# A change to a kernel

A Trainium2 kernel in Tile. Each change is traced through the code before it is run; then its result is given, and at the end why.

## The inputs

From the reference program:

~~~python
kernel_name = 'mk_gps_d1_gnn_r16_367c94'
~~~

The reference program's inputs, by name, type and shape:

~~~text
x: float32 [6250, 256]
src: int32 [100000]
dst: int32 [100000]
edge_weight: float32 [100000]
L0_gnn_W: float32 [256, 256]
L0_gnn_b: float32 [256]
L0_gnn_gamma: float32 [256]
L0_gnn_beta: float32 [256]
L0_mix_Wq: float32 [256, 256]
L0_mix_Wkv: float32 [512, 256]
L0_mix_Wproj: float32 [256, 256]
L0_mix_bproj: float32 [256]
L0_ffn_gate_w: float32 [256, 16]
L0_ffn_gate_b: float32 [16]
L0_ffn_w1: float32 [16, 256, 512]
L0_ffn_b1: float32 [16, 512]
L0_ffn_w2: float32 [16, 512, 256]
L0_ffn_b2: float32 [16, 256]
L0_ffn_gamma: float32 [256]
L0_ffn_beta: float32 [256]
~~~

## The kernel

This version passes the check below. Parts that the changes do not touch are left out, as marked.

~~~python
import heapq
from contextlib import ExitStack
import concourse.bass as bass
import concourse.tile as tile
from concourse import mybir
from concourse._compat import with_exitstack
from concourse.bass import IndirectOffsetOnAxis
from concourse.masks import make_identity
F32 = mybir.dt.float32
BF = mybir.dt.bfloat16
I32 = mybir.dt.int32
I16 = mybir.dt.int16
AF = mybir.ActivationFunctionType
OP = mybir.AluOpType
AX = mybir.AxisListType
P = 128
N = 6250
D = 256
NT = (N + P - 1) // P
NFULL = N // P
GRP = 4
NG = (NT + GRP - 1) // GRP
HEAD = 32
EPS = 1e-5
E_ALL = 100000
EP = 125
EC = E_ALL // EP
BLK = 256
NB = (E_ALL + NT * (BLK - 1)) // BLK
NCOL = NB * BLK // P
DEGC = 8
NE = 16
F = 512
FJ = F // P
KB = (2 * N + NE * (BLK - 1)) // BLK
WROW = 2 * F + FJ * D + FJ + D
def rows(t):
    return min(P, N - t * P)
def bucket(nc, pool, psum, key, n_buckets, n_blocks, pos, blk_of, ones, before):
    v = nc.vector
    p, n = key.shape
    cnt = pool.tile([p, n_buckets], F32, name="cnt")
    one_b = pool.tile([p, n], BF, name="one_b")
    v.memset(one_b, 1.0)
    v.memset(pos, 1.0)
    for t in range(n_buckets):
        hit = pool.tile([p, n], BF, name="hit", bufs=3)
        v.tensor_scalar(hit, key, float(t), None, op0=OP.is_equal, op1=OP.add,
                        accum_out=cnt[:, t:t + 1])
    tot = psum.tile([p, 64], F32, name="tot")
    nc.tensor.matmul(tot[:, :n_buckets], ones[:p, :p], cnt, start=True, stop=True)
    pre = psum.tile([p, 64], F32, name="pre")
    nc.tensor.matmul(pre[:, :n_buckets], before[:p, :p], cnt, start=True, stop=True)
    nblk_i = pool.tile([p, n_buckets], I32, name="nblk_i")
    v.tensor_scalar(nblk_i, tot[:, :n_buckets], float(BLK - 1), None, op0=OP.add)
    v.tensor_scalar(nblk_i, nblk_i, 8, None, op0=OP.logical_shift_right)
    nblk = pool.tile([p, n_buckets], F32, name="nblk")
    v.tensor_copy(nblk, nblk_i)
    first = pool.tile([p, n_buckets], F32, name="first")
    v.tensor_tensor_scan(first, ones[:p, :n_buckets], nblk, 0.0, op0=OP.mult, op1=OP.add)
    v.tensor_sub(first, first, nblk)
    base = pool.tile([p, n_buckets], F32, name="base")
    v.scalar_tensor_tensor(base, first, float(BLK), pre[:, :n_buckets], op0=OP.mult, op1=OP.add)
    for t in range(n_buckets):
        hit = pool.tile([p, n], BF, name="hit", bufs=3)
        v.tensor_scalar(hit, key, float(t), None, op0=OP.is_equal)
        run = pool.tile([p, n], F32, name="run", bufs=2)
        v.tensor_tensor_scan(run, one_b, hit, base[:, t:t + 1], op0=OP.mult, op1=OP.add)
        v.copy_predicated(pos, hit.bitcast(I16), run)
    iota_b = pool.tile([p, n_blocks], F32, name="iota_b")
# ... lines 71 to 75 left out
CPR = 8
EW = CPR * P
ER = (E_ALL + EW - 1) // EW
NCH = (E_ALL + P - 1) // P
NCA = ER * CPR
PADC = E_ALL - (ER - 1) * EW
NWIN = NCH // CPR + 2
HI = P // 16
HB = 168
NB3 = 2 * D
LAG = 6
SETS = ((8, 14, 20, 27, 34, 40), (NT,))
USUAL = [2 * 40 + 10, 2 * (NT - 40) + 10]
MOST = [(2 * n * P + NE * (P - 1)) // P for n in (40, NT - 40)]
WA = 2 * F
def group_of(c):
    return (c + CPR // 2) // CPR
def load_rows(eng, t, a):
    n = (ER - 2) * EW
    eng.dma_start(t[:ER - 2, :], a[:n].rearrange("(p c) -> p c", p=ER - 2))
    eng.dma_start(t[ER - 2:ER - 1, :], a[n:n + EW].rearrange("(p c) -> p c", p=1))
    eng.dma_start(t[ER - 1:ER, :PADC], a[n + EW:].rearrange("(p c) -> p c", p=1))
class Weave:
    def __init__(self):
        self.steps, self.count = [], 0
    def add(self, at, piece):
        heapq.heappush(self.steps, (at, self.count, piece))
        self.count += 1
    def run(self, slot):
        while self.steps and self.steps[0][0] <= slot:
            at, n, piece = heapq.heappop(self.steps)
            wait = next(piece, None)
            if wait is not None:
                heapq.heappush(self.steps, (slot + wait, n, piece))
@with_exitstack
def gps_layer(ctx: ExitStack, tc: tile.TileContext, x, src, dst, ew, **rest):
    nc = tc.nc
    v = nc.vector
    top = ctx.enter_context(tc.tile_pool(name="top", bufs=1))
    X = top.tile([P, NT, D], F32, name="X")
    rows3 = top.tile([P, 3, EW], F32, name="rows3")
    loc_e, src_e, ew_e = rows3[:ER, 0, :], rows3[:ER, 1, :].bitcast(I32), rows3[:ER, 2, :]
    flag = top.tile([1, 1], I32, name="flag")
    with tc.tile_pool(name="chk", bufs=1) as cp, \
            tc.tile_pool(name="chk_ps", bufs=1, space=bass.MemoryType.PSUM) as cps:
        dst_e = cp.tile([ER, EW], I32, name="dst_e")
# ... lines 122 to 131 left out
        lo = cp.tile([ER, CPR], F32, name="lo")
        nc.gpsimd.iota(lo, pattern=[[P // 2, 2], [0, CPR // 2]], base=-(P // 2), channel_multiplier=P // 2,
                       allow_small_or_imprecise_dtypes=True)
# ... lines 135 to 137 left out
        ends = cp.tile([ER, 2], F32, name="ends")
        v.tensor_reduce(ends[:, 0:1], loc_e, axis=AX.X, op=OP.max)
        v.tensor_reduce(ends[:, 1:2], loc_e, axis=AX.X, op=OP.min)
        outside = cp.tile([ER, 2], F32, name="outside")
        v.tensor_scalar(outside[:, 0:1], ends[:, 0:1], float(P), None, op0=OP.is_ge)
        v.tensor_scalar(outside[:, 1:2], ends[:, 1:2], 0.0, None, op0=OP.is_lt)
        one = cp.tile([ER, 1], F32, name="one")
        v.memset(one, 1.0)
        n_out = cps.tile([1, 2], F32, name="n_out")
        nc.tensor.matmul(n_out, one, outside, start=True, stop=True)
        tot = cp.tile([1, 1], F32, name="tot")
        v.tensor_reduce(tot, n_out, axis=AX.X, op=OP.add)
        v.tensor_scalar(flag, tot, 0.0, None, op0=OP.is_equal)
    ok = nc.values_load(flag[0:1, 0:1], min_val=0, max_val=1,
                        skip_runtime_bounds_check_because="a comparison's result")
    with tc.If(ok) as cmp:
# ... lines 154 to 156 left out
def by_hand(tc):
    return tc.manual_schedule(engines={mybir.EngineType.PE, mybir.EngineType.DVE, mybir.EngineType.Activation,
                                       mybir.EngineType.SP})
@with_exitstack
def windowed_layer(ctx: ExitStack, tc: tile.TileContext, X, rows3, W, b, gamma, beta, wqT, wkvT, wprojT, bproj,
# ... lines 162 to 164 left out
    act = nc.scalar.activation
    loc_e, src_e, ew_e = rows3[:ER, 0, :], rows3[:ER, 1, :].bitcast(I32), rows3[:ER, 2, :]
    def bcast(ap, n):
        return bass.AP(tensor=ap.tensor, offset=ap.offset, ap=[[0, P], [1, n]])
    keep = ctx.enter_context(tc.tile_pool(name="w_keep", bufs=1))
    dram = ctx.enter_context(tc.tile_pool(name="w_dram", bufs=1, space=bass.MemoryType.DRAM))
    hs = dram.tile([N, D], F32, name="w_hs")
    xslots = [dram.tile([m * P, D], F32, name=f"w_xslots{i}") for i, m in enumerate(MOST)]
    yslots = [dram.tile([m * P, D], F32, name=f"w_yslots{i}") for i, m in enumerate(MOST)]
    hand = ctx.enter_context(ExitStack())
    hand.enter_context(by_hand(tc))
    def one(shape, name, dt=F32):
        return keep.tile(shape, dt, name=name)
    ident = one([P, P], "ident")
    make_identity(nc, ident)
    iota_row = one([P, P], "iota_row")
    nc.gpsimd.iota(iota_row, pattern=[[1, P]], base=0, channel_multiplier=0,
                   allow_small_or_imprecise_dtypes=True)
    iota_g = one([P, 2, P], "iota_g")
    nc.gpsimd.iota(iota_g[:, 0, :], pattern=[[-P // 2, 2], [1, P // 2]], base=P // 2, channel_multiplier=0,
                   allow_small_or_imprecise_dtypes=True)
    nc.gpsimd.iota(iota_g[:, 1, :], pattern=[[1, P]], base=0, channel_multiplier=0,
                   allow_small_or_imprecise_dtypes=True)
    iota_p = one([P, 1], "iota_p")
    nc.gpsimd.iota(iota_p, pattern=[[0, 1]], base=0, channel_multiplier=1,
                   allow_small_or_imprecise_dtypes=True)
    zero_b = one([P, 512], "zero_b", BF)
    v.memset(zero_b, 0.0)
    ones = one([P, P], "ones")
    v.memset(ones, 1.0)
    before = one([P, P], "before")
    v.tensor_scalar(before, iota_row, iota_p, None, op0=OP.is_gt)
    tok = one([P, NT], "tok")
    nc.gpsimd.iota(tok, pattern=[[P, NT]], base=0, channel_multiplier=1,
                   allow_small_or_imprecise_dtypes=True)
    v.tensor_scalar(tok, tok, float(N), 64.0, op0=OP.is_ge, op1=OP.mult)
    eps_t = one([P, 1], "eps_t")
    v.memset(eps_t, EPS)
# ... lines 203 to 226 left out
    def stats(pool, mv, src_tile):
        r = src_tile.shape[0]
        st = pool.tile([P, 6], F32, name="bnst", bufs=4)
        v.bn_stats(st[:r], src_tile)
        v.bn_aggr(mv, st[:r])
    def inv_std(pool, rs, var):
        sd = pool.tile([P, rs.shape[1]], F32, name="sd", bufs=2)
        p = rs.shape[0]
        act(sd[:p], var, AF.Sqrt, bias=eps_t[:p], scale=1.0)
        v.reciprocal(rs, sd[:p])
    def minus_mean(nm, mv, rs):
        v.scalar_tensor_tensor(nm, mv[:, :, 0], -1.0, rs, op0=OP.mult, op1=OP.mult)
    msg = ctx.enter_context(ExitStack())
    wp = msg.enter_context(tc.tile_pool(name="w_wts", bufs=1))
    def weight(ap, n, name, home=None):
        w = wp.tile([P, 2, n], F32, name=name) if home is None else home
        nc.sync.dma_start(w, ap.rearrange("(k p) n -> p k n", p=P))
        return w
    early = wp.tile([P, 2 * WROW], F32, name="early")
    used = [0]
    def part(*shape):
        n = 1
        for d in shape:
            n *= d
        a = early[:, used[0]:used[0] + n]
        used[0] += n
        if len(shape) == 2:
            a = a.rearrange("p (a b) -> p a b", a=shape[0])
        return a
# ... lines 256 to 260 left out
    par = wp.tile([P, 2, D], F32, name="par")
    for i, a in enumerate((gamma, beta)):
        nc.sync.dma_start(par[:, i, :], bcast(a, D))
    gb = wp.tile([P, NE], F32, name="gb")
    nc.sync.dma_start(gb, bcast(gate_b, NE))
    with tc.tile_pool(name="deg", bufs=1) as sp, \
            tc.tile_pool(name="deg_ps", bufs=1, space=bass.MemoryType.PSUM) as sps:
        spread = sp.tile([16, 8, P], F32, name="spread")
# ... lines 269 to 271 left out
        rowf = sp.tile([1, NB3], F32, name="rowf")
        nc.scalar.dma_start(rowf[:, :D], b.rearrange("(p c) -> p c", p=1))
        nc.scalar.dma_start(rowf[:, D:2 * D], bproj.rearrange("(p c) -> p c", p=1))
        row3 = sp.tile([1, 3, NB3], BF, name="row3")
        loc_i = sp.tile([P, NCA], I16, name="loc_i")
        def columns(rows_e, outs):
            for h in range(2):
                tp = sps.tile([P, CPR // 2, ER], F32, name="tpe", bufs=2)
                for j in range(CPR // 2):
                    c0 = (h * CPR // 2 + j) * P
                    nc.tensor.transpose(tp[:, j, :], rows_e[:, c0:c0 + P], ident[:ER, :ER])
                for o, copy in outs:
                    copy(o.rearrange("e (p j) -> e j p", j=CPR)[:, h * CPR // 2:(h + 1) * CPR // 2, :], tp)
        columns(loc_e, [(loc_i, v.tensor_copy), (loc_t, nc.scalar.copy)])
        columns(ew_e, [(w_t, nc.scalar.copy)])
        lo_i = sp.tile([P, NCA], I16, name="lo_i")
        hi_i = sp.tile([P, NCA], I16, name="hi_i")
        v.tensor_scalar(lo_i, loc_i, 15, None, op0=OP.bitwise_and)
        v.tensor_scalar(hi_i, loc_i, 4, None, op0=OP.logical_shift_right)
        lo_b = sp.tile([P, NCA], BF, name="lo_b")
        hi_b = sp.tile([P, NCA], BF, name="hi_b")
        v.tensor_copy(lo_b, lo_i)
        v.tensor_copy(hi_b, hi_i)
        def thirds(o, a):
            left = sp.tile([P, NCA], F32, name="left", bufs=2)[:a.shape[0], :a.shape[1]]
            v.tensor_copy(o[:, 0, :], a)
            v.tensor_sub(left, a, o[:, 0, :])
            v.tensor_copy(o[:, 1, :], left)
            v.tensor_sub(left, left, o[:, 1, :])
            v.tensor_copy(o[:, 2, :], left)
        w3 = sp.tile([P, 3, NCA], BF, name="w3")
        thirds(w3, w_t)
        deg = sps.tile([16, 3, 512], F32, name="deg")
        for i in range(3):
            nc.tensor.matmul(deg[:, i, :3 * HB], zero_b[:, :16], zero_b[:, :3 * HB], start=True, stop=False)
        C = NCA // 4
        for c0 in range(0, NCA, C):
            lo1 = sp.tile([P, 16, C], BF, name="lo1", bufs=2)
            for i in range(16):
                v.tensor_scalar(lo1[:, i, :], lo_b[:, c0:c0 + C], float(i), None, op0=OP.is_equal)
            hw = sp.tile([P, HI, 3, C], BF, name="hw", bufs=2)
# ... lines 313 to 326 left out
            if c0 == 0:
                sf = sp.tile([ER, EW], F32, name="sf")
# ... lines 329 to 333 left out
        for t in range(NT):
            r = rows(t)
            halves.append(sp.tile([P, 6], F32, name="bnst", bufs=4))
# ... lines 337 to 344 left out
        deg16 = sp.tile([16, 3, HB], F32, name="deg16")
# ... lines 346 to 348 left out
        dps = sps.tile([P, NT], F32, name="dps")
# ... lines 350 to 352 left out
        sdeg = sp.tile([P, NT], F32, name="sdeg")
# ... lines 354 to 357 left out
    sums = msg.enter_context(tc.tile_pool(name="w_sums", bufs=1))
    AGG = sums.tile([P, NT, D], F32, name="AGG")
    TG = 7
# ... lines 361 to 372 left out
    mp = msg.enter_context(tc.tile_pool(name="w_msg", bufs=4))
    aps = msg.enter_context(tc.tile_pool(name="acc_ps", bufs=2, space=bass.MemoryType.PSUM))
    ps = msg.enter_context(tc.tile_pool(name="mix_ps", bufs=6, space=bass.MemoryType.PSUM))
    def bank(name):
        return ps.tile([P, 512], F32, name=name, tag="bank")
    def transposes(dst_ps, src_tile):
        r = src_tile.shape[0]
        for k in range(2):
            nc.tensor.transpose(dst_ps[:, k, :r], src_tile[:, k * P:(k + 1) * P], ident[:r, :r])
# ... lines 382 to 386 left out
    XA = 5
# ... lines 388 to 391 left out
    M = wp.tile([P, 2, D], F32, name="M")
    ksum = wp.tile([P, D], F32, name="ksum")
    kx = []
    def elu1(q, e, a):
        r = a.shape[0]
        act(e[:r], a, AF.Exp)
        act(q[:r], a, AF.Relu)
        v.scalar_tensor_tensor(q[:r], e[:r], 1.0, q[:r], op0=OP.min, op1=OP.add)
    def attend(t):
# ... lines 401 to 406 left out
        xnT = mp.tile([P, 2, P], F32, name="xnT", bufs=2)
# ... lines 408 to 412 left out
        kf = mp.tile([P, D], F32, name="q", bufs=3)
        elu1(kf, mp.tile([P, D], F32, name="e", bufs=2), kp[:r, :D])
# ... lines 415 to 450 left out
    def add_bias(a, o):
        r, n = a.shape
        nc.tensor.matmul(a, ones3[:, :r], bias3[:, o:o + n], start=False, stop=True)
    def residual(ts_):
        n = len(ts_)
        mv = mp.tile([P, n, 2], F32, name="mv", bufs=3)
        rs = mp.tile([P, n], F32, name="rs", bufs=3)
        v.memset(mv, 1.0)
        R = [rows(t) for t in ts_]
        xn, xgT, q, h, qT, y, yT = [], [], [], [], [], [], []
        for i, t in enumerate(ts_):
            r = R[i]
            xn.append(mp.tile([P, D], F32, name="xn", bufs=5))
# ... lines 464 to 466 left out
        for i, t in enumerate(ts_):
# ... lines 468 to 472 left out
            xgT.append(mp.tile([P, 4, P], F32, name="xgT", bufs=3))
# ... lines 474 to 476 left out
        for i, t in enumerate(ts_):
# ... lines 478 to 481 left out
            q.append(mp.tile([P, D], F32, name="q", bufs=3))
            elu1(q[i], mp.tile([P, D], F32, name="e", bufs=2), qh[:r, :D])
# ... lines 484 to 487 left out
            h.append(mp.tile([P, D], F32, name="h", bufs=5))
# ... lines 489 to 491 left out
            qk = mp.tile([P, D], F32, name="qk", bufs=1)
            v.tensor_mul(qk[:r], q[i][:r], ksum[:r])
            den = mp.tile([P, 8], F32, name="den", bufs=2)
# ... lines 495 to 501 left out
        for i, t in enumerate(ts_):
# ... lines 503 to 505 left out
            qT.append(mp.tile([P, 2, P], F32, name="qT", bufs=4))
# ... lines 507 to 529 left out
        for i, t in enumerate(ts_):
            r = R[i]
            y.append(mp.tile([P, D], F32, name="y2", bufs=2))
# ... lines 533 to 535 left out
        for i, t in enumerate(ts_):
# ... lines 537 to 539 left out
            yT.append(mp.tile([P, 2, P], F32, name="yT", bufs=2))
# ... lines 541 to 550 left out
    def own_terms():
        for t in range(NT):
            r = rows(t)
            nc.scalar.mul(AGG[:r, t, :], AGG[:r, t, :], dinv[:r, t:t + 1])
            yield 3
    def state(name):
        s = {"fill": one([P, NE], f"fill_{name}"), "had": one([P, NE], f"had_{name}"),
             "open": one([P, NE], f"open_{name}"), "next": one([P, 1], f"next_{name}"),
             "queue": one([P, 1], f"queue_{name}"), "code": one([P, 1], f"code_{name}"),
             "last": one([P, 1], f"last_{name}"),
             "rows": one([1, 2, P], f"rows_{name}", I32)}
        for a in ("fill", "had", "open", "next", "queue", "code", "last"):
            v.memset(s[a], 0.0)
        return s
    states = [state(f"s{z}") for z in range(len(SETS))]
    def top2(a, b):
        n = b - a
        full = [P, n, NE]
        lg = logits[:, a:b, :]
        ie = iota_row[:, None, :NE].to_broadcast(full)
        key = mp.tile([P, n, 2], F32, name="key", bufs=1)
        best = mp.tile([P, n, 2], F32, name="best", bufs=1)
        hit = mp.tile(full, F32, name="top_hit", bufs=1)
        for k in range(2):
            v.tensor_reduce(best[:, :, k], lg, axis=AX.X, op=OP.max)
            v.tensor_tensor(hit, lg, best[:, :, k:k + 1].to_broadcast(full), op=OP.is_lt)
            yield 1
            v.scalar_tensor_tensor(hit, hit, float(NE), ie, op0=OP.mult, op1=OP.add)
            v.tensor_reduce(key[:, :, k], hit, axis=AX.X, op=OP.min)
            yield 1
            if k == 0:
# ... lines 582 to 586 left out
    def small(name, n=NE, dt=F32):
        return mp.tile([P, n], dt, name=name, bufs=1)
    def listed(s, ps_row, lo, hi, most):
        code = mp.tile([1, P], I32, name="code_i", bufs=1)[:, lo:hi]
        v.tensor_tensor(code, ps_row[0:1, lo:hi], iota_row[0:1, lo:hi], op=OP.add)
        part_i = mp.tile([1, P], I32, name="part_i", bufs=1)[:, lo:hi]
        v.tensor_scalar(part_i, code, 255, None, op0=OP.bitwise_and)
        v.tensor_scalar(s["rows"][:, 0, lo:hi], part_i, float(most - 1), float(P), op0=OP.min, op1=OP.mult)
        v.tensor_scalar(part_i, code, 8, None, op0=OP.logical_shift_right)
        v.tensor_scalar(s["rows"][:, 1, lo:hi], part_i, float(NE - 1), float(P), op0=OP.min, op1=OP.mult)
    def route(z, a, b, lo, hi, flush):
# ... lines 598 to 600 left out
        def each(c):
            return c[:, :, None].to_broadcast(big)
        key = (yield from top2(a, b)).rearrange("p t k -> p (t k)")
        hits = mp.tile(big, BF, name="hits", bufs=1)
        v.tensor_tensor(hits, key[:, None, :].to_broadcast(big),
                        iota_row[:, :NE, None].to_broadcast(big), op=OP.is_equal)
        cnt = small("cnt")
        v.tensor_reduce(cnt, hits, axis=AX.X, op=OP.add)
        yield 1
        tots = bank("tots")
        nc.tensor.matmul(tots[:, :NE], ones, cnt, start=True, stop=True)
        nc.tensor.matmul(tots[:, NE:2 * NE], before, cnt, start=True, stop=True)
        run = mp.tile(big, F32, name="run", bufs=1)
        v.tensor_tensor_scan(run.rearrange("p e i -> p (e i)"), ones[:, 0:1].to_broadcast([P, NE * n2]),
                             hits.rearrange("p e i -> p (e i)"), 0.0, op0=OP.mult, op1=OP.add)
        upto = small("upto")
        v.tensor_tensor_scan(upto, ones[:, :NE], cnt, 0.0, op0=OP.mult, op1=OP.add)
        v.tensor_sub(upto, upto, cnt)
        yield 1
        tot_i = small("tot_i", dt=I32)
        v.tensor_tensor(tot_i, tots[:, :NE], s["fill"], op=OP.add)
        whole_i = small("whole_i", dt=I32)
        v.tensor_scalar(whole_i, tot_i, 7, None, op0=OP.logical_shift_right)
        whole = small("whole")
# ... lines 625 to 630 left out
        v.tensor_tensor(new, whole, some, op=OP.add)
# ... lines 632 to 637 left out
        v.tensor_tensor_scan(start, ones[:, :NE], done, s["queue"], op0=OP.mult, op1=OP.add)
        v.tensor_copy(s["next"], upto_new[:, NE - 1:])
        v.tensor_copy(s["queue"], start[:, NE - 1:])
# ... lines 641 to 645 left out
        v.scalar_tensor_tensor(base, s["fill"], -1.0, tots[:, NE:2 * NE], op0=OP.add, op1=OP.add)
# ... lines 647 to 652 left out
        v.tensor_scalar(jump, jump, float(P), None, op0=OP.mult)
        v.tensor_scalar(bound, bound, float(P), None, op0=OP.mult)
        yield 1
        v.tensor_tensor(run, run, each(base), op=OP.add)
        over = mp.tile(big, F32, name="over", bufs=1)
        v.tensor_tensor(over, run, each(bound), op=OP.is_ge)
        v.tensor_tensor(over, over, each(jump), op=OP.mult)
        yield 1
        v.tensor_tensor(run, run, over, op=OP.add)
        v.tensor_tensor(run, run, hits, op=OP.mult)
# ... lines 663 to 666 left out
        begin = mp.tile([P, NE, 2], F32, name="begin", bufs=1)
        d = mp.tile([P, NE * 2 + 1], F32, name="d", bufs=1)
# ... lines 669 to 672 left out
        v.tensor_copy(d[:, 0:1], s["last"])
        v.scalar_tensor_tensor(d2[:, :, 0], iota_row[:, :NE], 256.0, s["open"], op0=OP.mult, op1=OP.add)
        v.scalar_tensor_tensor(d2[:, :, 1], iota_row[:, :NE], 256.0, first, op0=OP.mult, op1=OP.add)
        v.tensor_tensor(d2, d2, begin, op=OP.subtract)
        yield 1
        v.tensor_copy(s["last"], d[:, 2 * NE:])
        step = small("step", 2 * NE)
        v.tensor_sub(step, d[:, 1:], d[:, :2 * NE])
        v.scalar_tensor_tensor(step, begin.rearrange("p e i -> p (e i)"), iota_p, step, op0=OP.is_le, op1=OP.mult)
        add = small("add", 1)
        v.tensor_reduce(add, step, axis=AX.X, op=OP.add)
        v.tensor_tensor(s["code"], s["code"], add, op=OP.add)
        if not flush:
            v.tensor_copy(s["fill"], left_i)
            v.tensor_copy(s["had"], some)
            v.scalar_tensor_tensor(first, upto_new, -1.0, s["open"], op0=OP.add, op1=OP.subtract)
            v.tensor_scalar(new, new, 0.0, None, op0=OP.is_gt)
            v.tensor_tensor(first, first, new, op=OP.mult)
            v.tensor_tensor(s["open"], s["open"], first, op=OP.add)
        v.scalar_tensor_tensor(usual, s["queue"][0:1, :], float(hi), usual,
                               op0=OP.is_le if flush else OP.is_ge, op1=OP.mult)
        yield 1
        row = bank("row")
        nc.tensor.matmul(row[0:1, :P], s["code"], ident, start=True, stop=True)
        listed(s, row, lo, hi, MOST[z])
    def scatter(z, n, a, b):
        for t in range(a, b):
            r = rows(t)
            place = homes["token"].take()
            y = place()
            act(y[:r], X[:r, t, :], AF.Identity, bias=nm2[:r, t:t + 1], scale=rs2[:r, t:t + 1])
            yield 1
            for k in range(2):
                i = nc.gpsimd.indirect_dma_start(
                    out=xslots[z], out_offset=IndirectOffsetOnAxis(ap=slot_i[:r, t, k:k + 1], axis=0),
                    in_=y[:r], in_offset=None).ins
                for m in range(n + 1):
                    tc.declare_no_dep(i, group=f"tokens{z}_{m}", reason="every token has slots of its own")
                tc.declare_no_dep(i, group=f"loads{z}", reason="blocks that are read are full")
                tc.add_to_no_dep_group(f"tokens{z}_{n}", i)
                if k == 0:
                    yield 1
            homes["token"].give(place)
    def zeros(z):
        zero = zero_b.bitcast(F32)
        for s in range(0, MOST[z] * P, 8 * P):
            q = min(8, MOST[z] - s // P)
            nc.sync.dma_start(xslots[z][s:s + q * P, :].rearrange("(p q) c -> p q c", q=q),
                              zero[:, None, :].to_broadcast([P, q, D]))
            yield 6
    def token_weights(a, b):
        ex = mp.tile([P, NT], F32, name="ex", bufs=1)[:, a:b]
        act(ex, w12[:, a:b, 1], AF.Exp)
        yield 2
        v.tensor_scalar(w12[:, a:b, 1], ex, 1.0, None, op0=OP.add)
        v.reciprocal(w12[:, a:b, 0], w12[:, a:b, 1])
        v.tensor_mul(w12[:, a:b, 1], ex, w12[:, a:b, 0])
    loaded = {}
    issued = [None]
    def sync(to, source):
        issued[0] = nc.sync.dma_start(to, source).ins
        return issued[0]
    def expert(z, n, j, homes, bank, gap, copy_h):
        def row(i):
            if not loaded.get((z, i)):
                _, regs = nc.values_load_multi_w_load_instructions(
                    states[z]["rows"][0:1, i, j:min(j // 8 * 8 + 8, ends[z, j])], engines=[mybir.EngineType.SP],
                    min_val=0, max_val=((MOST[z] if i == 0 else NE) - 1) * P,
                    skip_runtime_bounds_check_because="bounded by a minimum where it is computed")
                loaded[z, i] = list(regs)
            return loaded[z, i].pop(0)
        at, slots = row(1), row(0)
        wp_ = homes["w"].take()
        w = wp_()[:, :WROW]
        sync(w[:, :WA], experts[bass.ds(at, P), :WA])
        xp = homes["x"].take()
        xs = xp()
        i = sync(xs, xslots[z][bass.ds(slots, P), :])
        if n is not None:
            for m in range(n + 1, len(SETS[z])):
                tc.declare_no_dep(i, group=f"tokens{z}_{m}", reason="a full block takes no more tokens")
            tc.add_to_no_dep_group(f"loads{z}", i)
# ... lines 755 to 801 left out
    def combine(ts_, held, homes, pool, last):
        n = len(ts_)
        mv = pool.tile([P, n, 2], F32, name="mv", bufs=3)
        rs = pool.tile([P, n], F32, name="rs", bufs=3)
        v.memset(mv, 1.0)
        got, ys = {}, []
        for i, t in enumerate(ts_):
# ... lines 809 to 815 left out
            y = pool.tile([P, D], F32, name="xn", bufs=5)
# ... lines 817 to 829 left out
        for i, t in enumerate(ts_):
# ... lines 831 to 833 left out
            o = pool.tile([P, D], F32, name="h", bufs=5)
# ... lines 835 to 839 left out
        def __init__(self, *places):
            self.free = list(places)
        def take(self):
            for i, (tiles, get) in enumerate(self.free):
                if read.issuperset(tiles):
                    place = self.free.pop(i)
                    return Place(place)
            raise AssertionError("no place")
        def give(self, place):
            self.free.append(place.place)
    class Place:
        def __init__(self, place):
            self.place = place
        def __call__(self):
            return self.place[1]()
    def spare(t, n=1):
        return range(t, t + n), lambda: AGG[:, t:t + n, :].rearrange("p t c -> p (t c)")
    hTs = [wp.tile([P, F], F32, name=f"hT{j}") for j in range(2)]
# ... lines 858 to 872 left out
    at += 14
    fill = 8
    for z in range(len(SETS)):
        weave.add(fill, zeros(z))
        fill += 6 * ((MOST[z] + 7) // 8)
    block, ends = 0, {}
    a = 0
    for z, phases in enumerate(SETS):
        lo = 0
        for n, b in enumerate(phases):
            flush = n == len(phases) - 1
            for t0 in range(a, b, 2):
                t1 = min(b, t0 + 2)
                at = max(at, min(NCH, 16 * t1 + 4) + LAG + 3)
                weave.add(at, residual(range(t0, t1)))
                last_at = at
                at += 16
            hi = USUAL[z] if flush else 2 * (b - (SETS[z - 1][-1] if z else 0)) - 11
            ready = last_at + 44
            weave.add(ready, route(z, a, b, lo, hi, flush))
            if flush:
                weave.add(ready + 6, token_weights(0 if z == 0 else SETS[0][-1], b))
            ready += 15
            weave.add(ready, scatter(z, n, a, b))
            ready += 2 * (b - a) + 3
            for j in range(lo, hi):
                ends[z, j] = hi
                block = max(block + (4 if flush else 8 if n < 3 else 6), ready)
                weave.add(block, expert(z, n, j, homes, bank, (4, 3) if n < 3 and z == 0 else (5, 4),
                                        nc.scalar.copy if z else v.tensor_copy))
            lo, a = hi, b
        if z == 0:
            ready_a = block + 18
    last = par
    def load_last():
        nc.sync.dma_start(last[:, 0, :], bcast(f_gamma, D))
        nc.sync.dma_start(last[:, 1, :], bcast(f_beta, D))
        return
        yield
    weave.add(last_at + 40, load_last())
    at = ready_a
    for t0 in range(0, NT, 2):
        if t0 == SETS[0][-1]:
            at = max(at, block + 18)
        weave.add(at, combine(range(t0, min(NT, t0 + 2)), USUAL, homes, mp, last))
        at += 6
    hrow = rows3.rearrange("p a (i d) -> p (a i) d", d=D)
    NROW = 3 * EW // D
    hrows, hots, accs = {}, {}, {}
    slot = 0
    while slot < NCH + LAG or weave.steps:
        c = slot
        if c < NCH:
# ... lines 926 to 929 left out
            hots[c] = mp.tile([P, P], F32, name="hot", bufs=LAG + 2)
# ... lines 931 to 933 left out
        if 0 <= c < NCH:
# ... lines 935 to 937 left out
            if begin:
                accs[g] = aps.tile([P, D], F32, name="acc")
# ... lines 940 to 953 left out
    hand.close()
    again = nc.values_load(usual_i[0:1, 0:1], min_val=0, max_val=1,
                           skip_runtime_bounds_check_because="a comparison's result")
    with tc.If(again), ExitStack() as tail:
        tail.enter_context(by_hand(tc))
        mp = tail.enter_context(tc.tile_pool(name="w_again", bufs=2))
        ps = tail.enter_context(tc.tile_pool(name="w_again_ps", bufs=8, space=bass.MemoryType.PSUM))
        last = mp.tile([P, 2, D], F32, name="last", bufs=1)
        nc.sync.dma_start(last[:, 0, :], bcast(f_gamma, D))
        nc.sync.dma_start(last[:, 1, :], bcast(f_beta, D))
        def places(n, size, name):
            tiles = [mp.tile([P, size], F32, name=f"{name}{j}", bufs=1) for j in range(n)]
            return Places(*[((), lambda t=t: t) for t in tiles])
# ... lines 967 to 971 left out
        for z, s in enumerate(states):
            row = bank("row")
            nc.tensor.matmul(row[0:1, :P], s["code"], ident, start=True, stop=True)
            listed(s, row, 0, MOST[z], MOST[z])
            for j in range(MOST[z]):
                ends[z, j] = MOST[z]
                weave.add(block, expert(z, None, j, homes, bank, (5, 4), v.tensor_copy))
                block += 4
        block += 18
        for t0 in range(0, NT, 2):
            weave.add(block, combine(range(t0, min(NT, t0 + 2)), MOST, homes, mp, last))
            block += 6
        slot = 0
# ... lines 985 to 988 left out
def general_layer(ctx: ExitStack, tc: tile.TileContext, X, src, dst, ew, W, b, gamma, beta, wqT, wkvT,
# ... lines 990 to 992 left out
    def bcast(ap, n):
        return bass.AP(tensor=ap.tensor, offset=ap.offset, ap=[[0, P], [1, n]])
    keep = ctx.enter_context(tc.tile_pool(name="keep", bufs=1))
    dram = ctx.enter_context(tc.tile_pool(name="dram", bufs=1, space=bass.MemoryType.DRAM))
    hs = dram.tile([N, D], F32, name="hs")
    slots = dram.tile([P * NCOL, 3], I32, name="slots")
    xslots = dram.tile([KB * BLK, D], F32, name="xslots")
    yslots = dram.tile([KB * BLK, D], F32, name="yslots")
    ident = keep.tile([P, P], F32, name="ident")
    make_identity(nc, ident)
    iota_row = keep.tile([P, P], F32, name="iota_row")
    nc.gpsimd.iota(iota_row, pattern=[[1, P]], base=0, channel_multiplier=0,
                   allow_small_or_imprecise_dtypes=True)
    iota_p = keep.tile([P, 1], F32, name="iota_p")
    nc.gpsimd.iota(iota_p, pattern=[[0, 1]], base=0, channel_multiplier=1,
                   allow_small_or_imprecise_dtypes=True)
    ones = keep.tile([P, P], F32, name="ones")
    v.memset(ones, 1.0)
    before = keep.tile([P, P], F32, name="before")
    v.tensor_scalar(before, iota_row, iota_p, None, op0=OP.is_gt)
    eps_t = keep.tile([P, 1], F32, name="eps_t")
    v.memset(eps_t, EPS)
    heads = keep.tile([P, P], F32, name="heads")
# ... lines 1016 to 1018 left out
    dinv = keep.tile([P, NT], F32, name="dinv")
    tile_off = keep.tile([P, NB], I32, name="tile_off")
    mv1 = keep.tile([P, NT, 2], F32, name="mv1")
    v.memset(mv1, 1.0)
    rs1 = keep.tile([P, NT], F32, name="rs1")
    logits = keep.tile([P, NT, NE], F32, name="logits")
    v.memset(logits, 0.0)
    w12 = keep.tile([P, NT, 2], F32, name="w12")
    slot_i = keep.tile([P, NT, 2], I32, name="slot_i")
    wrow_i = keep.tile([P, KB], I32, name="wrow_i")
    last = keep.tile([P, 2, D], F32, name="last")
    AGG = keep.tile([P, NT, D], F32, name="AGG")
    v.memset(AGG[:, NFULL, :], 0.0)
    def stats(pool, mv, src_tile):
        r = src_tile.shape[0]
        st = pool.tile([P, 6], F32, name="bnst", bufs=4)
        v.bn_stats(st[:r], src_tile)
        v.bn_aggr(mv, st[:r])
    def inv_std(pool, rs, var):
        sd = pool.tile([P, rs.shape[1]], F32, name="sd", bufs=2)
        p = rs.shape[0]
        nc.scalar.activation(sd[:p], var, AF.Sqrt, bias=eps_t[:p], scale=1.0)
        v.reciprocal(rs, sd[:p])
    def normalise(dst_tile, src_tile, mv, rs):
        v.tensor_scalar(dst_tile, src_tile, mv[:, 0:1], rs, op0=OP.subtract, op1=OP.mult)
    edge = ctx.enter_context(ExitStack())
    epool = edge.enter_context(tc.tile_pool(name="edge", bufs=1, side="right"))
    pack = epool.tile([EP, EC, 3], I32, name="pack")
    packf = pack.bitcast(F32)
    addr = epool.tile([EP, EC], I32, name="addr")
    with tc.tile_pool(name="sort", bufs=1) as sp, \
            tc.tile_pool(name="sort_ps", bufs=1, space=bass.MemoryType.PSUM) as sps:
        dst_i = sp.tile([EP, EC], I32, name="dst_i")
        src_i = sp.tile([EP, EC], I32, name="src_i")
        ew_t = sp.tile([EP, EC], F32, name="ew_t")
# ... lines 1054 to 1056 left out
        empty = sp.tile([P, NCOL * 3], I32, name="empty")
# ... lines 1058 to 1064 left out
        tid_i = sp.tile([EP, EC], I32, name="tid_i")
        v.tensor_scalar(tid_i, dst_i, 7, None, op0=OP.logical_shift_right)
        tid = sp.tile([EP, EC], BF, name="tid")
        v.tensor_copy(tid, tid_i)
        loc_i = sp.tile([EP, EC], I32, name="loc_i")
# ... lines 1070 to 1073 left out
        pos = sp.tile([EP, EC], F32, name="pos")
        blk_of = sp.tile([EP, NB], F32, name="blk_of")
        bucket(nc, sp, sps, tid, NT, NB, pos, blk_of, ones, before)
        v.tensor_scalar(tile_off[:EP], blk_of, float(D), None, op0=OP.mult)
        pos_i = sp.tile([EP, EC], I32, name="pos_i")
# ... lines 1079 to 1081 left out
        v.scalar_tensor_tensor(addr, loc_i, float(NCOL), tid_i, op0=OP.mult, op1=OP.add)
# ... lines 1083 to 1089 left out
        deg = sps.tile([P, 64], F32, name="deg")
        for c0 in range(0, EC, DEGC):
            loc = sp.tile([EP, DEGC, P], F32, name="loc", bufs=2)
            v.tensor_tensor(loc, packf[:, c0:c0 + DEGC, 1:2].to_broadcast([EP, DEGC, P]),
                            iota_row[:EP, None, :].to_broadcast([EP, DEGC, P]), op=OP.is_equal)
            wt = sp.tile([EP, DEGC, NT], F32, name="wt", bufs=2)
# ... lines 1096 to 1102 left out
        sdeg = sp.tile([P, NT], F32, name="sdeg")
# ... lines 1104 to 1109 left out
    apool = attn.enter_context(tc.tile_pool(name="attn", bufs=1))
    qT = apool.tile([P, 2, N], F32, name="qT")
    with tc.tile_pool(name="proj", bufs=2) as wp, \
            tc.tile_pool(name="proj_ps", bufs=2, space=bass.MemoryType.PSUM) as ps, \
            tc.tile_pool(name="ctx_ps", bufs=1, space=bass.MemoryType.PSUM) as cps:
        def weight(ap, n, name):
            w = wp.tile([P, 2, n], F32, name=name, bufs=1)
            nc.scalar.dma_start(w, ap.rearrange("(k p) n -> p k n", p=P))
            return w
# ... lines 1119 to 1122 left out
        for i in range(2):
            va = wp.tile([P, 2, P + 1], F32, name=f"vaug{i}", bufs=1)
            v.memset(va[:, :, P:], 1.0)
            vaug.append(va)
        ctx_ps = [cps.tile([P, 512], F32, name=f"ctx{j}") for j in range(2)]
        def elu1(dst_tile, src_ps, shape, name):
            r, n = src_ps.shape
            e = wp.tile(shape, F32, name=name, bufs=1)
            v.tensor_scalar(e[:r, :n], src_ps, 0.0, None, op0=OP.min)
            nc.scalar.activation(e[:r, :n], e[:r, :n], AF.Exp)
            v.scalar_tensor_tensor(dst_tile, src_ps, 0.0, e[:r, :n], op0=OP.max, op1=OP.add)
        for g in range(NG):
            t0, t1 = g * GRP, min(NT, (g + 1) * GRP)
            n = min(N, t1 * P) - t0 * P
            xnT = wp.tile([P, 2, GRP * P], F32, name="xnT", bufs=1)
            for t in range(t0, t1):
                r, o = rows(t), (t - t0) * P
                xn = wp.tile([P, D], F32, name="xn", bufs=3)
                normalise(xn[:r], X[:r, t, :], mv1[:r, t, :], rs1[:r, t:t + 1])
                tp = ps.tile([P, 2, P], F32, name="tp")
# ... lines 1143 to 1145 left out
                kv = ps.tile([P, 2 * D], F32, name="kv")
# ... lines 1147 to 1151 left out
                kf = wp.tile([P, D], F32, name="kf")
                elu1(kf[:r], kv[:r, :D], [P, D], "ke")
                hp = ps.tile([P, 512], F32, name="qh")
# ... lines 1155 to 1161 left out
            for j in range(2):
                qp = ps.tile([P, 512], F32, name="qh")
# ... lines 1164 to 1173 left out
        ctx_bd = wp.tile([P, 2, P], F32, name="ctx_bd", bufs=1)
        sum_bd = wp.tile([P, 2, P], F32, name="sum_bd", bufs=1)
# ... lines 1176 to 1178 left out
        for g in range(NG):
            n0, n1 = g * 512, min(N, (g + 1) * 512)
            n = n1 - n0
            for j in range(2):
                num = ps.tile([P, 512], F32, name="kv")
                nc.tensor.matmul(num[:, :n], ctx_bd[:, j, :], qT[:, j, n0:n1], start=True, stop=True)
                den = ps.tile([P, 512], F32, name="qh")
                nc.tensor.matmul(den[:, :n], sum_bd[:, j, :], qT[:, j, n0:n1], start=True, stop=True)
                inv = wp.tile([P, 512], F32, name="qe", bufs=1)
# ... lines 1188 to 1191 left out
    with tc.tile_pool(name="msg", bufs=4) as mp, \
            tc.tile_pool(name="msg_ps", bufs=4, space=bass.MemoryType.PSUM) as ps:
        es = mp.tile([P, NCOL, 3], I32, name="es", bufs=1)
# ... lines 1195 to 1198 left out
        for k in range(NB):
# ... lines 1200 to 1205 left out
            part = ps.tile([P, D], F32, name="part")
            for u in range(2):
                c = 2 * k + u
                hrow = mp.tile([P, D], F32, name="hrow", bufs=8)
# ... lines 1210 to 1212 left out
                hot = mp.tile([P, P], F32, name="hot")
# ... lines 1214 to 1218 left out
    with tc.tile_pool(name="res", bufs=3) as ep, \
            tc.tile_pool(name="res_ps", bufs=2, space=bass.MemoryType.PSUM) as ps:
        par = ep.tile([P, 4, D], F32, name="par", bufs=1)
        for i, a in enumerate((b, gamma, beta, bproj)):
            nc.scalar.dma_start(par[:, i, :], bcast(a, D))
        gb = ep.tile([P, NE], F32, name="gb", bufs=1)
        nc.scalar.dma_start(gb, bcast(gate_b, NE))
        wproj_sb = ep.tile([P, 2, D], F32, name="wproj_sb", bufs=1)
        nc.scalar.dma_start(wproj_sb, wprojT.rearrange("(k p) n -> p k n", p=P))
        gw = ep.tile([P, 2, NE], F32, name="gw", bufs=1)
        nc.scalar.dma_start(gw, gate_w.rearrange("(k p) n -> p k n", p=P))
        RG = 7
        for t0 in range(0, NT, RG):
            ts_ = range(t0, t0 + RG)
            mv = ep.tile([P, RG, 2], F32, name="mv", bufs=2)
            rs = ep.tile([P, RG], F32, name="rs", bufs=2)
# ... lines 1235 to 1242 left out
            mv2 = ep.tile([P, RG, 2], F32, name="mv2", bufs=2)
            rs2 = ep.tile([P, RG], F32, name="rs2", bufs=2)
            v.memset(mv2, 1.0)
            for t in ts_:
# ... lines 1247 to 1251 left out
                xn = ep.tile([P, D], F32, name="xn")
# ... lines 1253 to 1255 left out
                mix = ps.tile([P, D], F32, name="mix")
# ... lines 1257 to 1259 left out
                m = ep.tile([P, D], F32, name="m")
# ... lines 1261 to 1266 left out
            for t in ts_:
                r, i = rows(t), t - t0
                normalise(AGG[:r, t, :], X[:r, t, :], mv2[:r, i, :], rs2[:r, i:i + 1])
                tp = ps.tile([P, 2, P], F32, name="tp")
                for k in range(2):
                    nc.tensor.transpose(tp[:, k, :r], AGG[:r, t, k * P:(k + 1) * P], ident[:r, :r])
                yT = ep.tile([P, 2, P], F32, name="yT")
                nc.scalar.copy(yT[:, :, :r], tp[:, :, :r])
                gl = ps.tile([P, NE], F32, name="gl")
# ... lines 1276 to 1279 left out
    with tc.tile_pool(name="gate", bufs=1) as gp, \
            tc.tile_pool(name="gate_ps", bufs=1, space=bass.MemoryType.PSUM) as gps:
        full = [P, NT, NE]
        ie = iota_row[:, None, :NE].to_broadcast(full)
        key = gp.tile([P, NT, 2], F32, name="key")
        top = gp.tile([P, NT, 2], F32, name="top")
        hit = gp.tile(full, F32, name="top_hit")
# ... lines 1287 to 1295 left out
        ex = gp.tile([P, NT], F32, name="ex")
        nc.scalar.activation(ex, w12[:, :, 1], AF.Exp)
        den = gp.tile([P, NT], F32, name="den")
# ... lines 1299 to 1301 left out
        tok = gp.tile([P, NT], F32, name="tok")
        nc.gpsimd.iota(tok, pattern=[[P, NT]], base=0, channel_multiplier=1,
                       allow_small_or_imprecise_dtypes=True)
        v.tensor_scalar(tok, tok, float(N), 64.0, op0=OP.is_ge, op1=OP.mult)
        keyb = gp.tile([P, 2 * NT], BF, name="keyb")
        v.tensor_tensor(keyb.rearrange("p (t k) -> p t k", k=2), key,
                        tok[:, :, None].to_broadcast([P, NT, 2]), op=OP.add)
        pos = gp.tile([P, 2 * NT], F32, name="kpos")
        blk_of = gp.tile([P, KB], F32, name="kblk")
        bucket(nc, gp, gps, keyb, NE, KB, pos, blk_of, ones, before)
        v.tensor_scalar(slot_i.rearrange("p t k -> p (t k)"), pos, -1.0, None, op0=OP.add)
        v.tensor_scalar(wrow_i, blk_of, float(P), iota_p, op0=OP.mult, op1=OP.add)
# ... lines 1314 to 1321 left out
    with tc.tile_pool(name="ffn", bufs=2) as fp, \
            tc.tile_pool(name="ffn_ps", bufs=2, space=bass.MemoryType.PSUM) as ps:
        for k in range(KB):
            wt = fp.tile([P, WROW], F32, name="wt", bufs=3)
# ... lines 1326 to 1332 left out
            xs = fp.tile([P, 2, D], F32, name="xs", bufs=3)
            nc.sync.dma_start(xs, xslots[k * BLK:(k + 1) * BLK, :].rearrange("(u p) c -> p u c", p=P))
            tp = ps.tile([P, 2, BLK], F32, name="tp")
# ... lines 1336 to 1338 left out
            xT = fp.tile([P, 2, BLK], F32, name="xT")
            v.tensor_copy(xT, tp)
            hT = fp.tile([P, FJ, BLK], F32, name="hT")
            for j in range(FJ):
                hp = ps.tile([P, BLK], F32, name="hp")
# ... lines 1344 to 1347 left out
            y = fp.tile([P, 2, D], F32, name="y")
            for u in range(2):
                yp = ps.tile([P, D], F32, name="yp")
# ... lines 1351 to 1355 left out
    with tc.tile_pool(name="fin", bufs=3) as fp:
        RG = 7
        for t0 in range(0, NT, RG):
            mv = fp.tile([P, RG, 2], F32, name="mv", bufs=2)
            rs = fp.tile([P, RG], F32, name="rs", bufs=2)
            v.memset(mv, 1.0)
            for t in range(t0, t0 + RG):
                r = rows(t)
                y = AGG[:r, t, :]
                for k in range(2):
                    part = fp.tile([P, D], F32, name="part", bufs=6)
# ... lines 1367 to 1372 left out
            for t in range(t0, t0 + RG):
# ... lines 1374 to 1378 left out
                o = fp.tile([P, D], F32, name="o")
                v.tensor_add(o[:r], y, X[:r, t, :])
                nc.sync.dma_start(out[t * P:t * P + r, :], o[:r])
def kernel(**inputs):
# ... lines 1383 to 1403 left out
    for name, val in given.items():
        val = np.ascontiguousarray(val)
        arrays[f"in_{name}"] = val
        args[name] = nc.dram_tensor(f"in_{name}", val.shape, mybir.dt.from_np(val.dtype),
                                    kind="ExternalInput").ap()
    args["out"] = nc.dram_tensor("out_dram", (N, D), F32, kind="ExternalOutput").ap()
# ... lines 1410 to 1414 left out
~~~

## The check

Each version is built for the chip and then run in the instruction-level simulator with its race detector on. The run must end, and the outputs must be finite and agree with the reference within bounds. A version can fail by a data race, a semaphore race, a deadlock, NaN or inf, wrong values, a read of memory that it has not written, or a refusal by the build. The simulator fills memory that was never written with NaN and refuses most reads of bytes that still belong to an earlier tile. Tile gives a tile its slot at its first write; tiles of one tag take their slots in the order in which the code first writes them, while other ready work may be reordered; a deadlock over slots is found when the kernel is built.

## Change 1, to the kernel above

~~~diff
--- before.py
+++ after.py
@@ -887,7 +887,7 @@
                 weave.add(at, residual(range(t0, t1)))
                 last_at = at
                 at += 16
-            hi = USUAL[z] if flush else 2 * (b - (SETS[z - 1][-1] if z else 0)) - 11
+            hi = USUAL[z] if flush else 2 * (b - (SETS[z - 1][-1] if z else 0)) - 5
             ready = last_at + 44
             weave.add(ready, route(z, a, b, lo, hi, flush))
             if flush:
~~~

### Trace

1. One hunk, in the schedule loop of `windowed_layer`: for non-flush phases `hi` changes from `2 * (b - …) - 11` to `… - 5`. It touches the `lo, hi` passed to `route`, the slices `s["rows"][:, i, lo:hi]` in `listed`, the test on `usual`, `ends[z, j]`, the range of `expert` calls, and the reads of `xslots[z]` in DRAM. No pool, tag, bank or shape changes.

2. Values. `SETS[1] = (NT,)` has one phase, which is flush, so only z = 0 changes. For b = 8, 14, 20, 27, 34 the old `hi` is 5, 17, 29, 43, 57 and the new one is 11, 23, 35, 49, 63. The flush keeps `USUAL[0] = 90`. The ranges stay contiguous: 0:11, 11:23, 23:35, 35:49, 49:63, 63:90. All lie below P = 128 and `MOST[0] = (10240 + 2032) // 128 = 95`. The block total remains 90.

3. Are that many blocks full when they are read? After b tiles, 2·b·128 assignments are spread over 16 experts. Full blocks number 2b minus the leftover in blocks, and each expert holds 0 to 127 leftover tokens. With counts spread modulo 128 the leftover is about 16 × 63.5 / 128 ≈ 8 blocks, with a spread near 1.2. The old margin 11 covers this. The new test needs a leftover of at most 5 blocks. At b = 8 each expert averages 2048 / 16 = 128 tokens: one slightly below 128 has no full block, so about 8 to 10 are full against 11 asked. All five phases meeting the bound is improbable; the gate weights are not printed.

4. Is a shortfall detected? `v.scalar_tensor_tensor(usual, s["queue"][0:1, :], float(hi), usual, op0=OP.is_le if flush else OP.is_ge, op1=OP.mult)` sets `usual` to 0 when `queue < hi`. After `hand.close()`, `with tc.If(again)` reloads `last`, lists `0:MOST[z]`, reruns `expert(z, None, j, …)` for every block and reruns `combine` with `MOST`. The lines from `usual` to `usual_i` are left out. By design the final values are recomputed, but the first pass still runs its surplus blocks.

5. What does a surplus block j with `queue <= j < hi` read? `step` is masked by `begin <= iota_p`, so position j receives every step whose `begin` is at most j, and `code` there is the last `d` plus j. `listed` clamps the slot part to `most - 1` = 94 and the expert part to 15, so `bass.ds(slots, P)` and `bass.ds(at, P)` stay in bounds when `code` is non-negative. `begin` is written in lines left out. In the printed form the last segment is expert 15's `first`, and slots count upward from it. They reach expert 15's partly filled block or blocks not yet handed out.

6. Were those bytes written? `zeros(z)` clears all of `xslots[z]`: for z = 0, 12 DMAs from slot 8, six apart, ending at 74. The first `route` is added later: `at` ≥ 16·2 + 4 + 9 = 45, `last_at` ≥ 16·8 + 13 = 141. The zeroing carries no no-dep declaration, so Tile orders the loads after it. The surplus blocks hold zeros or tokens, which excludes NaN and unwritten reads.

7. Is the read ordered against later writers? The load `sync(xs, xslots[z][bass.ds(slots, P), :])` declares no dependency on `tokens{z}_{m}` for m > n, reason "a full block takes no more tokens". The scatter declares `tc.declare_no_dep(i, group=f"loads{z}", reason="blocks that are read are full")`. A surplus block is not full, so phase n + 1's `indirect_dma_start` writes rows inside it. Both edges are removed by these lines. The Trainium skill, "DMA: Bandwidth & Descriptors", states that only a wait on the completion semaphore orders two DMAs; here one is issued from SP and the other from GpSimd.

8. Does an indirect chain order them? Phase 0: blocks start at `ready` = `last_at` + 44 + 15 + 19 and step by 8, so j = 10 sits 80 slots later, at `last_at` + 158. Phase 1's `last_at` is about 96 later (t1 from 8 to 14), and its scatter runs from +155 to about +167. The loads of j = 9, 10 (+150, +158) fall beside those scatters. A chain would need the load's completion to pass through the expert's engines into the `act` that feeds the scatter, which cannot happen for j = 10 within a few slots. Phase 1 has 12 blocks over 96 slots and keeps the same overlap with phase 2.

9. Remaining places. Surplus blocks may repeat a slot and write `yslots` twice; that store is left out. `values_load_multi` groups still hold at most 8 and stop at `ends`. The denser overlap of `expert` calls is unchanged in spacing, so `Places.take` sees similar demand; the `homes` lines are left out.

10. Forecast. The fallback probably restores the values, so a wrong result ranks low. The fault met first is the unordered pair on `xslots[0]`: an SP load of a block that is not full against the next phase's scatter into it. It depends on the drawn gates leaving `queue < hi`, which step 3 makes likely. A data race is expected.

Verdict before the run: it fails with a data race (chance of passing: 17 in 100).

### Result

The version failed with a data race.

~~~text
RaceCondition: Single-core race (core 0)
READ(w_xslots0_119) without proper synchronization with prior op WRITE(w_xslots0_119) that updates DMASW0_49 to 2880, but this READ only waited on DMASW0_49 >= 2864. Both are SDMA packets (numbered per (queue, engine) ring, over the whole run, in the order their producers registered them): prior is packet #568 on SWDGE queue 0 (qPoolDynamic) engine 13; current is packets on HWDGE queue of SP (qSPDynamicHW) engines 0,1,2,3,4,5,6,7,8,9,10,11,12,13,14,15 (#180 on engine 0): different DMA queues, and nothing but a waited semaphore orders packets across queues. Remedy: wait the earlier DMA's semaph [cut]
Prior Instruction I-9130 :  PL DMACopy wait:S[Activation_49]>=722 out=[dt.float32@w_xslots0_119_set:[[256, 12160], [1, 256]]] in=[dt.float32@AGG_1419_set:[[12544, 128], [1, 256]], dt.int32@slot_i_162_set+48:[[98, 128], [1, 1]], R[Pool_last_index_9128]] queue=qPoolDynamic mode=Copy oob_is_err=True cce_op=AluOpType.bypass single_packet=False ant_dge_precooked=False  update:S[DMASW0_49]+=16
Current Instruction I-9311 :  SP DMACopy wait:S[DMAHW4_49]>=368 out=[dt.float32@AGG_1419_set+1280:[[12544, 128], [1, 256]], R64[SP_bcreg0_lo:SP_bcreg0_hi]] in=[dt.float32@w_xslots0_119_set:R[SP_tmp_52552][[256, 128], [1, 256]], R64[SP_bcreg0_lo:SP_bcreg0_hi]] queue=qSPDynamicHW mode=Copy oob_is_err=True cce_op=AluOpType.bypass single_packet=False ant_dge_precooked=True  update:S[DMAHW4_49]+=16
~~~

## Why change 1 failed

Another version passed the same check. Against the failing version (the hunks that bear on the fault; 2 others are left out):

~~~diff
--- before.py
+++ after.py
@@ -169,8 +169,8 @@
     keep = ctx.enter_context(tc.tile_pool(name="w_keep", bufs=1))
     dram = ctx.enter_context(tc.tile_pool(name="w_dram", bufs=1, space=bass.MemoryType.DRAM))
     hs = dram.tile([N, D], F32, name="w_hs")
-    xslots = [dram.tile([m * P, D], F32, name=f"w_xslots{i}") for i, m in enumerate(MOST)]
-    yslots = [dram.tile([m * P, D], F32, name=f"w_yslots{i}") for i, m in enumerate(MOST)]
+    xslots = [dram.tile([(m + 1) * P, D], F32, name=f"w_xslots{i}") for i, m in enumerate(MOST)]
+    yslots = [dram.tile([(m + 1) * P, D], F32, name=f"w_yslots{i}") for i, m in enumerate(MOST)]
     hand = ctx.enter_context(ExitStack())
     hand.enter_context(by_hand(tc))
     def one(shape, name, dt=F32):
@@ -586,14 +586,17 @@
         return key
     def small(name, n=NE, dt=F32):
         return mp.tile([P, n], dt, name=name, bufs=1)
-    def listed(s, ps_row, lo, hi, most):
+    def listed(s, ps_row, lo, hi, most, closed):
         code = mp.tile([1, P], I32, name="code_i", bufs=1)[:, lo:hi]
         v.tensor_tensor(code, ps_row[0:1, lo:hi], iota_row[0:1, lo:hi], op=OP.add)
-        part_i = mp.tile([1, P], I32, name="part_i", bufs=1)[:, lo:hi]
-        v.tensor_scalar(part_i, code, 255, None, op0=OP.bitwise_and)
-        v.tensor_scalar(s["rows"][:, 0, lo:hi], part_i, float(most - 1), float(P), op0=OP.min, op1=OP.mult)
-        v.tensor_scalar(part_i, code, 8, None, op0=OP.logical_shift_right)
-        v.tensor_scalar(s["rows"][:, 1, lo:hi], part_i, float(NE - 1), float(P), op0=OP.min, op1=OP.mult)
+        v.tensor_scalar(s["rows"][:, 1, lo:hi], code, 8, None, op0=OP.logical_shift_right)
+        v.tensor_scalar(s["rows"][:, 1, lo:hi], s["rows"][:, 1, lo:hi], float(NE - 1), float(P), op0=OP.min, op1=OP.mult)
+        v.tensor_scalar(code, code, 255, None, op0=OP.bitwise_and)
+        if not closed:
+            past = small("past", P)[0:1, lo:hi]
+            v.tensor_scalar(past, iota_row[0:1, lo:hi], s["queue"][0:1, :], 256.0, op0=OP.is_ge, op1=OP.mult)
+            v.tensor_tensor(code, code, past, op=OP.add)
+        v.tensor_scalar(s["rows"][:, 0, lo:hi], code, float(most), float(P), op0=OP.min, op1=OP.mult)
     def route(z, a, b, lo, hi, flush):
         s = states[z]
         n2 = 2 * (b - a)
@@ -694,7 +697,7 @@
         yield 1
         row = bank("row")
         nc.tensor.matmul(row[0:1, :P], s["code"], ident, start=True, stop=True)
-        listed(s, row, lo, hi, MOST[z])
+        listed(s, row, lo, hi, MOST[z], flush)
     def scatter(z, n, a, b):
         for t in range(a, b):
             r = rows(t)
@@ -715,8 +718,8 @@
             homes["token"].give(place)
     def zeros(z):
         zero = zero_b.bitcast(F32)
-        for s in range(0, MOST[z] * P, 8 * P):
-            q = min(8, MOST[z] - s // P)
+        for s in range(0, (MOST[z] + 1) * P, 8 * P):
+            q = min(8, MOST[z] + 1 - s // P)
             nc.sync.dma_start(xslots[z][s:s + q * P, :].rearrange("(p q) c -> p q c", q=q),
                               zero[:, None, :].to_broadcast([P, q, D]))
             yield 6
@@ -737,7 +740,7 @@
             if not loaded.get((z, i)):
                 _, regs = nc.values_load_multi_w_load_instructions(
                     states[z]["rows"][0:1, i, j:min(j // 8 * 8 + 8, ends[z, j])], engines=[mybir.EngineType.SP],
-                    min_val=0, max_val=((MOST[z] if i == 0 else NE) - 1) * P,
+                    min_val=0, max_val=(MOST[z] if i == 0 else NE - 1) * P,
                     skip_runtime_bounds_check_because="bounded by a minimum where it is computed")
                 loaded[z, i] = list(regs)
             return loaded[z, i].pop(0)
@@ -887,7 +890,7 @@
                 weave.add(at, residual(range(t0, t1)))
                 last_at = at
                 at += 16
-            hi = USUAL[z] if flush else 2 * (b - (SETS[z - 1][-1] if z else 0)) - 5
+            hi = USUAL[z] if flush else 2 * (b - (SETS[z - 1][-1] if z else 0)) - 11
             ready = last_at + 44
             weave.add(ready, route(z, a, b, lo, hi, flush))
             if flush:
~~~

The margin of 5 lets `hi` exceed `s["queue"]`, so `expert` loads a block that is not full. The prior write is the scatter with index `slot_i_162_set+48`: rows hold 98 entries, so t = 24, k = 0, phase 20 to 27 (n = 3). The read is `sync(xs, xslots[z][bass.ds(slots, P), :])`, likely of a phase n ≤ 2, for which "a full block takes no more tokens" drops the edge to that scatter. It waited for 2864; the scatter brings 2880.

Rule, from the message and the Trainium skill, "DMA: Bandwidth & Descriptors": only a waited completion semaphore orders two DMAs on different queues. The declarations stand in the passing kernel too, where `- 11` evidently kept every block listed before the flush full for these inputs, so no rows overlapped.

The other version restores `- 11`, which avoids the case only for such inputs. It also adds `past`, 256 where j ≥ `queue`; the `min` with `most` then sends the load to an added, zeroed block that no token should reach. That reads as a cure, but with `- 5` it is not run.

A chip leaves the pair unordered too. `usual` drops to 0 and `tc.If(again)` likely recomputes the output; the lines to `usual_i` are left out.

The trace in hindsight. Step 8's timing does not fit the message. Step 7 decided it, with step 3's estimate of about 8 blocks left over against a margin of 5; the result confirms `queue < hi` in an early phase. Step 8's "about 96 later" assumes the edge bound sets `at`, whose start is left out; otherwise the gap is shorter, down to 3 × 16 = 48. The pair reported involves the scatter of t = 24, not phase 1's, and its ids suggest the load was traced after it. Under step 8's assumption the last load of phase 2 (j = 34) stands at slot 495 and that scatter at slot 513, so no load of a phase n ≤ 2 would follow it. If the ids follow the traced order, the 96 is false. Step 5 guessed past the left-out `begin` lines; step 4 rests on those to `usual_i`. Step 9's repeated `yslots` store was not reported; the passing version adds a block to `yslots` too, likely for such stores, whose lines are left out.

To carry over. When a change moves a count or margin that decides which blocks are read early, find each `declare_no_dep` whose reason depends on that count and test the reason at the new value. A fallback that recomputes the output does not order the DMAs of the first pass.
